# A change to a kernel

A Trainium2 kernel in raw Bass. Each change is traced through the code before it is run; then its result is given, and at the end why.

## The inputs

From the reference program:

~~~python
kernel_name = 'mk_gps_d1_gnn_r8_2e20fa'
~~~

The reference program's inputs, by name, type and shape:

~~~text
x: float32 [12500, 256]
src: int32 [212500]
dst: int32 [212500]
edge_weight: float32 [212500]
L0_gnn_W1: float32 [256, 256]
L0_gnn_b1: float32 [256]
L0_gnn_W2: float32 [256, 256]
L0_gnn_b2: float32 [256]
L0_gnn_eps: float32 [1]
L0_mix_w_qkv: float32 [768, 256, 5]
L0_mix_bn_gamma: float32 [768]
L0_mix_bn_beta: float32 [768]
L0_mix_w_dw: float32 [768, 1, 5]
L0_mix_w_pw: float32 [768, 32, 1]
L0_mix_w_res: float32 [256, 512, 1]
L0_mix_b_res: float32 [256]
L0_ffn_attention_mask: float32 [8, 1, 1, 512]
L0_ffn_wr: float32 [256, 1]
L0_ffn_br: float32 [1]
L0_ffn_w1: float32 [256, 1024]
L0_ffn_b1: float32 [1024]
L0_ffn_w2: float32 [1024, 256]
L0_ffn_b2: float32 [256]
~~~

## The kernel

This version passes the check below. Parts that the changes do not touch are left out, as marked.

~~~python
from contextlib import ExitStack
import numpy as np
import concourse.bass as bass
from concourse import mybir
ALU = mybir.AluOpType
ACT = mybir.ActivationFunctionType
F32 = mybir.dt.float32
I32 = mybir.dt.int32
BF16 = mybir.dt.bfloat16
AX_X = mybir.AxisListType.X
P = 128
D = 256
C = 2
# ... lines 14 to 18 left out
WINDOWS = 4
G = 7
LN_EPS = 1e-5
# ... lines 22 to 27 left out
class Link:
    def __init__(self, eng, sem, per, i):
        self.eng, self.sem, self.per, self.n, self.i = eng, sem, per, 0, i
    def __call__(self, ins):
        self.n += 1
        ins.then_inc(self.sem, 1)
        self.eng.wait_ge(self.sem, self.i * self.per + self.n)
    def close(self):
        assert self.n == self.per, (self.n, self.per)
def build(nc, a, out):
    x, dst, edges = a["x"], a["dst"], a["edges"]
    N, E = x.shape[0], a["n_edges"]
    NT = -(-N // P)
    NS = NT // 2
    LAST = N - (NT - 1) * P
# ... lines 43 to 48 left out
    TOP = N // 2 - 1
# ... lines 50 to 52 left out
    with ExitStack() as ctx:
        def sb(name, shape, dt=F32):
            return ctx.enter_context(nc.sbuf_tensor(name, shape, dt))
        def psum(name, shape, dt=F32):
            return ctx.enter_context(nc.psum_tensor(name, shape, dt))
        def sem(name):
            return ctx.enter_context(nc.semaphore(name))
# ... lines 60 to 66 stand in the diff
        h0T = resident[:, :].rearrange("p (c n) -> p c n", c=C)
        window = [sb(f"window{b}", [P, SLOTS, 3], I32) for b in range(WINDOWS)]
        window_dst = [sb(f"window_dst{b}", [P, SLOTS]) for b in range(WINDOWS)]
        msg = [sb(f"msg{s}", [P, D]) for s in range(RING)]
        sel = [sb(f"sel{s}", [P, P]) for s in range(RING)]
        rem_msg = sb("rem_msg", [P, D])
        rem_sel = sb("rem_sel", [P, P])
        rem_edges = sb("rem_edges", [P, 3], I32)
        rem_dst = sb("rem_dst", [P, 1])
        bounds = sb("bounds", [1, 2 * NT], I32)
        ident = sb("ident", [P, P])
        zeros = sb("zeros", [P, P])
        ones = sb("ones", [P, P])
        below = sb("below", [P, P])
        iota = sb("iota", [P, P])
        tile_col = sb("tile_col", [P, NT])
        wqkvT = sb("wqkvT", [P, C, QC * P])
        mixW = sb("mixW", [P, QC, P])
        wresT = sb("wresT", [P, 4, D])
        w1T = sb("w1T", [P, C, D])
        w2T = sb("w2T", [P, C, D])
        b2_row = sb("b2_row", [P, D])
        bres_row = sb("bres_row", [P, D])
        wr_row = sb("wr_row", [P, D])
        cols = sb("cols", [P, 64])
        b1_col, br_col, eps_col, eps1_col = cols[:, 0:2], cols[:, 2:3], cols[:, 3:4], cols[:, 4:5]
        gam, bet, wdw = cols[:, 8:14], cols[:, 14:20], cols[:, 20:26]
# ... lines 94 to 99 stand in the diff
            n = 1
            for s in shape:
                n *= s
            v = base[:, at:at + n]
            if len(shape) == 2:
                v = v.rearrange("p (a b) -> p a b", b=shape[1])
            if len(shape) == 3:
                v = v.rearrange("p (a b c) -> p a b c", b=shape[1], c=shape[2])
            return v
        banks = [psum(f"bank{b}", [P, 512]) for b in range(5)]
        qkv = psum("qkv", [P, 3, 2, 2, P])
        agg = banks[3:5]
# ... lines 112 to 133 left out
        def tables_load(pool):
# ... lines 135 to 143 left out
            for k in range(2):
                nc.gpsimd.indirect_dma_start(
                    out=border[k][:NT].bitcast(I32), out_offset=None, in_=dst.rearrange("(r j) -> r j", j=P),
                    in_offset=bass.IndirectOffsetOnAxis(ap=lohi_i[:NT, k:k + 1], axis=0)
# ... lines 148 to 248 left out
        def tables_tensor(pe):
            pe.wait_ge(h0T_ready, 4 * G)
            pe.wait_ge(ends_ready, 1)
            for k in range(2):
                nc.tensor.transpose(banks[k][0:EC, 0:P], ends[:, k, :], ident[:, :]).then_inc(ends_turned, 1)
# ... lines 254 to 261 left out
        xlast_clear, s0_ready = sem("xlast_clear"), sem("s0_ready")
        xn_ready, xn_stored = sem("xn_ready"), [sem(f"xn_stored{h}") for h in range(2)]
        ln_in, ln_out, h0_ready = sem("ln_in"), sem("ln_out"), sem("h0_ready")
        h0_turned, h0T_ready, gram_used = sem("h0_turned"), sem("h0T_ready"), sem("gram_used")
# ... lines 266 to 275 left out
        def norm_cols(h):
            pair = [view(st[h], 56 + 16 * q, 2, 8)[:, :, 0:G] for q in range(3)]
            return pair + [st[h][:, 104 + 8 * q:104 + 8 * q + G] for q in range(4)]
        def newton(v, link, y, x_, t):
            link(v.tensor_tensor(t, y, y, ALU.mult))
            link(v.scalar_tensor_tensor(t, t, -0.5, x_, ALU.mult, ALU.mult))
            link(v.scalar_tensor_tensor(y, t, 1.5, y, ALU.add, ALU.mult))
# ... lines 283 to 288 left out
        def norm_sync(sp):
            def load(g, h):
                sp.dma_start(xb[h], node_rows(x, g * G, G)).then_inc(x_landed[h], 16)
            def store(g, h):
                sp.dma_start(node_rows(xn_dram, g * G, G), xnb[h]).then_inc(xn_stored[h], 16)
            load(0, 0)
            load(1, 1)
            with sp.Fori(0, NG // 2 - 2) as u:
                for h in range(2):
                    sp.wait_ge(xn_ready, u * 2 + (h + 1))
                    load(u * 2 + (h + 2), h)
                    store(u * 2 + h, h)
            sp.wait_ge(xn_ready, NG - 3)
            load(NG - 2, 0)
            store(NG - 4, 0)
            sp.wait_ge(xn_ready, NG - 2)
            sp.dma_start(xb[1][:, 0:G - 1], node_rows(x, (NG - 1) * G, G - 1)).then_inc(x_landed[1], 16)
            sp.wait_ge(xlast_clear, 1)
            sp.dma_start(xb[1][0:LAST, G - 1], x[(NT - 1) * P:N, :]).then_inc(x_landed[1], 16)
            store(NG - 3, 1)
            for h in range(2):
                sp.wait_ge(xn_ready, NG - 1 + h)
                store(NG - 2 + h, h)
        stats_ready = sem("stats_ready")
        def norm_vector(dve, stats_turn):
            v = nc.vector
            def step(g, h, landed, before):
                link = Link(dve, norm_link, NORM_LINKS, g)
                stats = view(st[h], 0, G, 6)
                mv = view(st[h], 42, G, 2)
                var, y, t, num, den, ln, s0 = norm_cols(h)
                dve.wait_ge(x_landed[h], landed)
                for k in range(G - 1):
                    v.bn_stats(stats[:, k], xb[h][:, k])
                v.bn_stats(stats[:, G - 1], xb[h][:, G - 1]).then_inc(stats_ready, 1)
                if isinstance(g, int):
                    dve.wait_ge(stats_ready, g + 1)
                else:
                    counted(dve, stats_ready, stats_turn)
# ... lines 328 to 333 stand in the diff
                newton(v, link, y, var, t)
                if before is not None:
                    dve.wait_ge(xn_stored[h], before * 16)
                    dve.wait_ge(h0_ready, before * (2 * G) + (h - 1) * G)
                for k in range(G):
                    ins = v.tensor_scalar(xnb[h][:, k], xb[h][:, k], mv[:, k, 0:1], y[:, 0, k:k + 1],
                                          ALU.subtract, ALU.mult)
# ... lines 341 to 346 stand in the diff
                link(v.tensor_scalar(den, num, -1.0, 1.0, ALU.mult, ALU.add))
                link(v.reciprocal(den, den))
# ... lines 349 to 354 stand in the diff
            step(2, 0, 32, 1)
# ... lines 356 to 368 left out
        def norm_scalar(act):
            turned = act.alloc_register("turned")
            act.reg_mov(turned, 1)
            load_ln_exp(act)
            def rsqrt_table(g, h):
# ... lines 374 to 377 left out
                nc.scalar.activation(y, t, ACT.Exp, scale=-0.5).then_inc(rsqrt_seed, 1)
                link.close()
            def log(g, h):
                num, den, ln, s0 = norm_cols(h)[3:]
                act.wait_ge(ln_in, g + 1)
                nc.scalar.activation(ln, num, ACT.Ln).then_inc(ln_out, 1)
            def scale(g, h, k):
                s0 = norm_cols(h)[6]
                if k == 0:
                    act.wait_ge(s0_ready, g + 1)
                    if not (isinstance(g, int) and g < 2):
                        act.wait_ge(gram_used, g * G - G)
                nc.scalar.activation(hb[h][:, k], xnb[h][:, k], ACT.Copy, scale=s0[:, k:k + 1]).then_inc(h0_ready, 1)
# ... lines 391 to 397 left out
            def step(g, h):
                rsqrt_table(g + 1, 1 - h)
                for k in range(G):
                    copy(g, k)
                    if k == 2:
                        log(g + 1, 1 - h)
                    if k >= G - 3:
                        for m in range(2 * (k - (G - 3)), 2 * (k - (G - 3)) + 2):
                            scale(g + 1, 1 - h, m)
                scale(g + 1, 1 - h, G - 1)
# ... lines 408 to 422 left out
            def step(g, h, first):
                for k in range(G):
                    pe.wait_ge(h0_ready, g * G + (k + 1))
                    if not first:
                        pe.wait_ge(h0T_ready, g * G + (k + 1 - G))
                    for c in range(C):
                        ins = nc.tensor.transpose(turn_bank[k][:, c * P:(c + 1) * P], hb[h][:, k, c * P:(c + 1) * P],
                                                  ident[:, :])
                    ins.then_inc(h0_turned, 1)
                    for c in range(C):
                        ins = nc.tensor.matmul(gram[:, c * D:(c + 1) * D], hb[h][:, k, c * P:(c + 1) * P], hb[h][:, k],
                                               start=False, stop=False, skip_group_check=True)
                    ins.then_inc(gram_used, 1)
# ... lines 436 to 445 left out
        gsb = view(work, 0, C, D)
        gw = view(work, 512, C, QC * P)
        bn_t = view(work, 2048 + 64, 64)
        gram_read, gw_done, gw_read, stat_done, bn_ready = (
            sem("gram_read"), sem("gw_done"), sem("gw_read"), sem("stat_done"), sem("bn_ready"))
        bn_link, bn_var_ready, bn_seed = sem("bn_link"), sem("bn_var_ready"), sem("bn_seed")
        bn_y = bn_t[:, 32:38]
        def bn_scalar(act):
            link = Link(act, act_bn_link, 1, 0)
            act.wait_ge(bn_var_ready, 1)
            link(nc.scalar.activation(bn_t[:, 40:46], bn_t[:, 16:22], ACT.Ln))
            nc.scalar.activation(bn_y, bn_t[:, 40:46], ACT.Exp, scale=-0.5).then_inc(bn_seed, 1)
        act_bn_link = sem("act_bn_link")
# ... lines 459 to 471 stand in the diff
                            ).then_inc(gram_read, 1)
# ... lines 473 to 475 left out
            v.tensor_scalar(eps1_col, eps_col, 1.0, None, ALU.add)
            dve.wait_ge(gw_done, 1)
            for c in range(C):
                v.tensor_tensor(gw[:, c, 0:512], gw_banks[c][0], wqkvT[:, c, 0:512], ALU.mult)
                ins = v.tensor_tensor(gw[:, c, 512:768], gw_banks[c][1], wqkvT[:, c, 512:768], ALU.mult)
            ins.then_inc(gw_read, 1)
            dve.wait_ge(stat_done, 1)
            link(v.tensor_copy(hm, banks[4][:, 8:8 + QC]))
            link(v.tensor_tensor(t1, hm, hm, ALU.mult))
            link(v.tensor_tensor(t1, banks[4][:, 0:QC], t1, ALU.subtract))
            link(v.tensor_scalar(t1, t1, 0.0, LN_EPS, ALU.max, ALU.add))
            v.tensor_copy(t1, t1).then_inc(bn_var_ready, 1)
            dve.wait_ge(bn_seed, 1)
            newton(v, link, bn_y, t1, t2)
            link(v.tensor_tensor(bn_a, bn_y, gam, ALU.mult))
            link(v.tensor_tensor(t2, hm, bn_a, ALU.mult))
            v.tensor_tensor(bn_b, bet, t2, ALU.subtract).then_inc(bn_ready, 1)
            link.close()
        def bn_tensor(pe):
# ... lines 495 to 497 left out
            for c in range(C):
                for part, (o, n) in enumerate(((0, 512), (512, 256))):
                    for b in range(C):
                        ins = nc.tensor.matmul(gw_banks[c][part], gsb[:, b, c * P:(c + 1) * P], wqkvT[:, b, o:o + n],
                                               start=(b == 0), stop=(b == C - 1))
            ins.then_inc(gw_done, 1)
            pe.wait_ge(gw_read, 1)
            for q in range(QC):
                for c in range(C):
                    nc.tensor.matmul(banks[4][:, q:q + 1], gw[:, c, q * P:(q + 1) * P], ones[:, 0:1],
                                     start=(c == 0), stop=(c == C - 1))
                for c in range(C):
# ... lines 510 to 517 stand in the diff
        v_raw = view(work, 3584, 512)
        rq = view(work, 9408, 512)
        om = view(work, 4096, 512)
        outT = view(work, 4608, 4, P)
        ft = [view(work, 5120 + D * h, D) for h in range(2)]
        sup = [view(work, 5632 + D * h, D) for h in range(2)]
        supT = view(work, 6144, C, 2 * P)
# ... lines 525 to 531 stand in the diff
        sq_ft = [view(work, 8832 + P * h, P).bitcast(BF16) for h in range(2)]
        mix_s = [view(work, 9216 + 64 * h, 64) for h in range(2)]
# ... lines 534 to 538 left out
        s_t = [m[:, 8:10] for m in mix_s]
        n3_y = [m[:, 10:11] for m in mix_s]
# ... lines 541 to 548 stand in the diff
        slot_used = sem("slot_used")
        msg_landed = [sem(f"msg_landed{q}") for q in range(RING)]
# ... lines 551 to 561 left out
        s_seed, var2_ready, var2_seed = sem("s_seed"), sem("var2_ready"), sem("var2_seed")
        act_mix_link, act_tail_link = sem("act_mix_link"), sem("act_tail_link")
# ... lines 564 to 573 stand in the diff
        DVE_AT = dict(scale=(4, 9), out=(7, 12), c=(10, 20), ft=(17, 31), sup=(20, 0), n4=0,
                      f=2, combine=(9, 10), rstd=20, tail_out=(20, 27), stage=(2, 20))
        def after(eng, s, v):
            if not (isinstance(v, int) and v <= 0):
                eng.wait_ge(s, v)
# ... lines 579 to 595 stand in the diff
                sp.dma_start(window[t % WINDOWS][:, :, :].rearrange("p k c -> p (k c)"),
                             edges[bass.ds(first * 3, 3 * WIN)].rearrange("(p n) -> p n", p=P)
                             ).then_inc(window_landed[t % WINDOWS], 16)
# ... lines 599 to 623 stand in the diff
                pool.wait_ge(xn_stored[h], 16 * (NG // 2))
# ... lines 625 to 628 left out
            def rem_chunk(t):
                counted(pool, rem_used, rem)
                at_ = pool.snap(rem_at, min_val=0, max_val=3 * E)
                pool.dma_start(rem_edges[:, :], edges[bass.ds(at_, 3 * P)].rearrange("(p n) -> p n", p=P)
# ... lines 633 to 636 left out
                nc.gpsimd.indirect_dma_start(out=rem_msg[:, :], out_offset=None, in_=xn_dram[:, :],
                                             in_offset=bass.IndirectOffsetOnAxis(ap=rem_edges[:, 0:1], axis=0)
# ... lines 639 to 646 left out
            for t in range(NT):
                pool.wait_ge(window_landed[t % WINDOWS], 16 * (t // WINDOWS + 1))
                for k in range(SLOTS):
                    q = (t * SLOTS + k) % RING
                    pool.wait_ge(slot_used, t * SLOTS + k + 1)
                    nc.gpsimd.indirect_dma_start(
                        out=msg[q][:, :], out_offset=None, in_=xn_dram[:, :],
                        in_offset=bass.IndirectOffsetOnAxis(ap=window[t % WINDOWS][:, k, 0:1], axis=0)
# ... lines 655 to 662 left out
        def main_scalar(act):
# ... lines 664 to 670 left out
            def mix_s_seed(i, h, link):
                act.wait_ge(nsq_ready, i * 2 + (h + 1))
                link(s.activation(s_t[h], nsq[h], ACT.Ln, bias=tiny_col))
                s.activation(s_y[h], s_t[h], ACT.Exp, scale=-0.5).then_inc(s_seed, 1)
            def mix_v(i, h, link):
# ... lines 676 to 681 left out
                s.activation(vs, v_in, ACT.Identity, scale=s_col[h], bias=att_eps_col).then_inc(vs_ready, 1)
# ... lines 683 to 685 left out
            def mix_n3(i, h, link):
# ... lines 687 to 689 left out
                s.activation(n3_y[h], n3_t[h], ACT.Exp, scale=-0.5).then_inc(n3_ready, 1)
            def mix_outT(i, h):
                act.wait_ge(om_turned, i * 2 + (h + 1))
                after(act, ft_done, i * 2 + h)
                s.activation(outT.rearrange("p c n -> p (c n)"), banks[OUT_BANK[h]][:, :], ACT.Copy
# ... lines 695 to 698 left out
            def mix_n4_seed(i, link):
                link(mix_n4(i, 1))
                link(s.activation(n4_t, n4sq, ACT.Ln, bias=tiny_col))
                s.activation(n4_y, n4_t, ACT.Exp, scale=-0.5).then_inc(n4_ready, 1)
            def mix_exp(i):
                act.wait_ge(n4c_ready, i + 1)
                s.activation(e4, n4, ACT.Exp, scale=-2.0).then_inc(th_ready, 1)
# ... lines 706 to 717 stand in the diff
                for c in range(C):
                    ins = s.activation(gT[:, c], banks[W1_BANK][:, c * D:(c + 1) * D], ACT.Relu, bias=b1_col[:, c:c + 1])
                ins.then_inc(g1_ready, 1)
            def mix_h2(i, q):
                after(act, s2_done, i * 2)
                act.wait_ge(h1_done, i * 3 + (q + 1))
                for e in range(2):
                    k = 2 * q + e
                    ins = s.activation(h2T[:, k], banks[H1_BANK[q]][:, e * D:(e + 1) * D], ACT.Relu,
                                       scale=bn_a[:, k:k + 1], bias=bn_b[:, k:k + 1])
                ins.then_inc(h2_ready, 1)
            def step(i, j):
                mix = Link(act, act_mix_link, 10, i)
                tail = Link(act, act_tail_link, 3, j)
                if j is not None:
                    mix_n4_seed(j, tail)
                    tail_supT(j, 0)
                    tail_supT(j, 1)
                    mix_exp(j)
                mix_norms(i, 0)
                mix_s_seed(i, 0, mix)
                if j is not None:
                    tail_g1(j)
                mix_v(i, 0, mix)
                mix_norms(i, 1)
                mix_s_seed(i, 1, mix)
                mix_n3(i, 0, mix)
                mix_outT(i, 0)
                mix_v(i, 1, mix)
                if j is not None:
                    tail_var_seed(j, tail)
                    tail.close()
                mix_n4(i, 0)
                last = isinstance(i, int) and i == NS - 1
                if not last:
                    mix_h2(i + 1, 0)
                    mix_h2(i + 1, 1)
                mix_n3(i, 1, mix)
                mix_outT(i, 1)
                mix.close()
# ... lines 758 to 763 stand in the diff
            step(1, 0)
# ... lines 765 to 767 left out
            tail = Link(act, act_tail_link, 3, NS - 1)
# ... lines 769 to 776 left out
        def main_vector(dve, stats_turn):
# ... lines 778 to 820 left out
            def mix_n4(i, link):
                dve.wait_ge(n4_ready, i + 1)
                newton(v, link, n4_y, n4sq, n4_t)
                v.tensor_tensor(n4, n4sq, n4_y, ALU.mult).then_inc(n4c_ready, 1)
            def mix_f(i, link):
# ... lines 826 to 828 left out
                link(v.reciprocal(n4_t, n4_t))
                link(v.tensor_tensor(e4, e4, n4_t, ALU.mult))
# ... lines 831 to 844 stand in the diff
                if isinstance(j, int):
# ... lines 846 to 863 stand in the diff
                mix = Link(dve, mix_link, MIX_LINKS, i)
                tail = Link(dve, tail_link, TAIL_LINKS, j)
                last = isinstance(i, int) and i == NS - 1
                for k in range(STEP_SLOTS):
# ... lines 868 to 875 left out
                    if j is not None:
                        if k == DVE_AT["sup"][1]:
# ... lines 878 to 931 left out
        def main_tensor(pe):
            te = nc.tensor
# ... lines 934 to 979 left out
            def mix_outT(i, j, h):
# ... lines 981 to 985 left out
                for c in range(4):
                    ins = te.transpose(banks[OUT_BANK[h]][:, c * P:(c + 1) * P], om[:, c * P:(c + 1) * P],
                                       ident[:, :])
                ins.then_inc(om_turned, 1)
            def mix_ft(i, j, h):
                pe.wait_ge(outT_ready, i * 2 + (h + 1))
                if h == 0 and j is not None:
                    pe.wait_ge(w2_read, j * 2 + 1)
                if h == 1:
                    if isinstance(i, int) and i == NS - 1:
                        pe.wait_ge(w2_read, j * 2 + 2)
                    else:
                        pe.wait_ge(h2_ready, i * 3 + 4)
                for c in range(4):
# ... lines 1000 to 1008 stand in the diff
            def tail_w1(j):
# ... lines 1010 to 1014 left out
                for m in range(C):
                    for c in range(C):
                        ins = te.matmul(banks[W1_BANK][:, m * D:(m + 1) * D], w1T[:, c, m * P:(m + 1) * P], supT[:, c],
                                        start=(c == 0), stop=(c == C - 1))
                ins.then_inc(w1_done, 1)
            def tail_w2(j, h):
                pe.wait_ge(g1_ready, j + 1)
                for c in range(C):
# ... lines 1023 to 1026 left out
            def step(i, j):
                for k in range(STEP_SLOTS):
                    edge(i, k)
                    if k % SLOTS == SLOTS - 1:
                        end_tile(i, k // SLOTS)
                    if j is not None:
                        for h in range(2):
                            if k == PE_AT["supT"][h]:
                                tail_supT(j, h)
                        if k == PE_AT["w1"]:
                            tail_w1(j)
                        for h in range(2):
                            if k == PE_AT["w2"][h]:
                                tail_w2(j, h)
                    for h in range(2):
                        if k == PE_AT["qkv"][h]:
                            mix_qkv(i, h)
                        if k == PE_AT["outT"][h]:
                            mix_outT(i, j, h)
                        if k == PE_AT["ft"][h]:
                            mix_ft(i, j, h)
                    for q in range(3):
                        if k == PE_AT["h1"][q] and not (isinstance(i, int) and i == NS - 1):
                            mix_h1(i + 1, q)
            pe.wait_ge(bounds_landed, 16)
# ... lines 1052 to 1057 stand in the diff
            step(1, 0)
            for i in range(2, NS - 1):
# ... lines 1060 to 1077 left out
        reach = view(resident, 17200, TRIES, NT)
# ... lines 1079 to 1083 left out
        hot_r = [view(resident, 14400 + G * P * q, G, P) for q in range(2)]
        hot_q = [view(resident, 14400 + 2 * G * P + G * QW * q, G, QW) for q in range(2)]
# ... lines 1086 to 1088 left out
        cnt_ready, tot_done, bit_link, route_link = sem("cnt_ready"), sem("tot_done"), sem("bit_link"), sem("route_link")
# ... lines 1090 to 1095 stand in the diff
            return nc.gpsimd.affine_select(out=dst_ap, in_=src_ap, compare_op=ALU.is_ge, fill=LOWEST, base=N - 1,
                                           pattern=[[-P, NT]], channel_multiplier=-1)
        def route_pool(pool):
# ... lines 1099 to 1101 left out
            nc.gpsimd.iota(p_col, [[0, 1]], base=0, channel_multiplier=1, allow_small_or_imprecise_dtypes=True
                           ).then_inc(route_consts, 1)
            pool.wait_ge(out_ready, 2 * NS)
# ... lines 1105 to 1107 left out
        def ranks(v, link, counts):
            link(v.tensor_copy(pre, counts[:, 0:NT]))
            link(v.tensor_tensor_scan(incl, ones[:, 0:NT], counts[:, P:P + NT], 0.0, ALU.mult, ALU.add))
            link(v.tensor_tensor(pre, pre, incl, ALU.add))
# ... lines 1112 to 1118 stand in the diff
            v.tensor_reduce(cnt, flag, AX_X, ALU.add).then_inc(cnt_ready, 1)
# ... lines 1120 to 1124 left out
            v.tensor_scalar(kcol, cge, float(2 * TOP - N - 1), float(N - TOP + 1), ALU.mult, ALU.add)
# ... lines 1126 to 1128 left out
            def search(turn, first, n):
                step = Link(dve, bit_link, 5, turn)
                values, low = bits[:, bass.ds(first, n)], bits_f[:, bass.ds(first, 1)]
# ... lines 1132 to 1135 left out
                dve.wait_ge(tot_done, turn + 2)
# ... lines 1137 to 1139 left out
                dve.wait_ge(inc_ready, turn + 1)
# ... lines 1141 to 1177 left out
        def route_tensor(pe):
            te = nc.tensor
            pe.wait_ge(cnt_ready, 1)
            pe.wait_ge(w2_read, 2 * NS)
            te.matmul(banks[0][:, 0:1], ones[:, :], cnt, start=True, stop=True).then_inc(tot_done, 1)
            pe.wait_ge(cnt_ready, 2)
            te.matmul(banks[0][:, 0:1], ones[:, :], cnts[:, 0:1], start=True, stop=True).then_inc(tot_done, 1)
            with pe.Fori(0, ROUNDS) as b:
                pe.wait_ge(cnt_ready, b + 3)
                te.matmul(banks[0][:, 0:TRIES], ones[:, :], cnts, start=True, stop=True).then_inc(tot_done, 1)
# ... lines 1188 to 1190 left out
            te.matmul(banks[1][:, P:P + NT], ones[:, :], eq, start=True, stop=True).then_inc(prefix_done, 1)
            pe.wait_ge(sel_set, 1)
            te.matmul(banks[2][:, 0:NT], below[:, :], selm, start=True, stop=True)
            te.matmul(banks[2][:, P:P + NT], ones[:, :], selm, start=True, stop=True).then_inc(prefix2_done, 1)
# ... lines 1195 to 1208 left out
        fw1 = view(resident, 2048, C, HID)
        fw2 = view(resident, 4096, HC, D)
        fb2_row = at(6144, D)
        fb1 = at(6400, HC)
        pairs = [[view(resident, 6912 + 1024 * f + 512 * j, 2, D) for j in range(2)] for f in range(2)]
        xT = [view(resident, 8960 + 512 * f, C, 2 * P) for f in range(2)]
        hT = view(resident, 9984, HC, 2 * P)
        y_row = [[at(at_ + D * j, D) for j in range(2)] for at_ in (12032, 13856)]
        o_row = [[at(12544 + 512 * f + D * j, D) for j in range(2)] for f in range(2)]
        gather_id = [at(13568 + 2 * f, 2).bitcast(I32) for f in range(2)]
# ... lines 1219 to 1224 stand in the diff
            sem("x_turned"), sem("xT_ready"), sem("hid_done"), sem("hid_read"), sem("y_done"), sem("y_read"),
# ... lines 1226 to 1237 left out
        def ffn_pool(pool):
# ... lines 1239 to 1241 left out
            def gather(g, f):
                if isinstance(g, int):
                    pool.wait_ge(ids_staged, g + 1)
                else:
# ... lines 1246 to 1252 stand in the diff
                if isinstance(g, int):
# ... lines 1254 to 1256 left out
            def scatter(f, tiles=2, n=P):
                for j in range(tiles):
# ... lines 1259 to 1267 stand in the diff
            with pool.Fori(0, (GN - 3) // 2) as u:
# ... lines 1269 to 1281 left out
        def ffn_scalar(act):
            s = nc.scalar
            def turned(g, f):
                act.wait_ge(x_turned, g + 1)
                after(act, hid_done, g * 4 - 4)
                s.activation(xT[f].rearrange("p c n -> p (c n)"), banks[0][:, :], ACT.Copy).then_inc(xT_ready, 1)
# ... lines 1288 to 1297 left out
            turned(0, 0)
            for g in range(2):
                hidden(g)
                turned(g + 1, 1 - g)
            with act.Fori(1, GN // 2) as u:
                for f in range(2):
                    hidden(u * 2 + f)
                    turned(u * 2 + (f + 1), 1 - f)
            hidden(GN - 1)
        def ffn_vector(dve):
            v = nc.vector
# ... lines 1309 to 1316 stand in the diff
                v.tensor_scalar(w_sel[f], w_sel[f], br_col, None, ALU.add).then_inc(w_ready, 1)
            def result(g, f):
                dve.wait_ge(y_done, g + 1)
                dve.wait_ge(w_ready, g + 1)
# ... lines 1321 to 1326 left out
                v.tensor_copy(scatter_id[f], ids[:, bass.ds(g * 2, 2)])
                for j in range(2):
                    ins = v.scalar_tensor_tensor(o_row[f][j], y_row[f][j], w_sel[f][:, j:j + 1], pairs[f][j][:, 0],
# ... lines 1330 to 1344 left out
            group(GN - 3, 0)
# ... lines 1346 to 1356 stand in the diff
                        ins = te.transpose(banks[0][:, (c * 2 + j) * P:(c * 2 + j + 1) * P],
                                           pairs[f][j][:, 1, c * P:(c + 1) * P], ident[:, :])
                ins.then_inc(x_turned, 1)
            def hidden(g, f):
                pe.wait_ge(xT_ready, g + 1)
                for q in range(4):
                    after(pe, hid_read, g * 4 + (q - 3))
                    for e in range(2):
                        k = 2 * q + e
                        for c in range(C):
                            ins = te.matmul(hid_banks[q][:, e * D:(e + 1) * D], fw1[:, c, k * P:(k + 1) * P], xT[f][:, c],
                                            start=(c == 0), stop=(c == C - 1))
# ... lines 1369 to 1474 left out
~~~

## The check

Each version is built for the chip and then run in the instruction-level simulator with its race detector on. The run must end, and the outputs must be finite and agree with the reference within bounds. A version can fail by a data race, a semaphore race, a deadlock, NaN or inf, wrong values, a read of memory that it has not written, or a refusal by the build. The simulator fills memory that was never written with NaN and refuses most reads of bytes that still belong to an earlier tile.

## Change 1, to the kernel above

~~~diff
--- before.py
+++ after.py
@@ -60,7 +60,7 @@
         def dram(name, shape, dt=F32):
             return nc.dram_tensor(name, shape, dt, kind="Internal").ap()
         xn_dram = dram("xn_dram", (NT * P, D))
-        pair_dram = dram("pair_dram", (NT * P, 2 * D))
+        token_dram = dram("token_dram", (NT * P, 2))
         tile_ends_dram = dram("tile_ends_dram", (2, EC, P))
         bounds_dram = dram("bounds_dram", (NT, 2), I32)
         resident = sb("resident", [P, C * NT * P])
@@ -94,6 +94,12 @@
         bn_a, bn_b = cols[:, 26:32], cols[:, 32:38]
         att_eps_col, tiny_col = cols[:, 38:39], cols[:, 39:40]
         h0_sums = sb("h0_sums", [P, C, NT])
+        node_mean = sb("node_mean", [P, NT])
+        node_std = sb("node_std", [P, NT])
+        node_inv = sb("node_inv", [P, NT])
+        out_mv = sb("out_mv", [P, NT, 2])
+        out_y = sb("out_y", [P, NT])
+        token = sb("token", [P, NT, 2])
         route_w = sb("route_w", [P, NT])
         work = sb("work", [P, 11072])
         def view(base, at, *shape):
@@ -328,6 +334,7 @@
                 for k in range(G - 1):
                     v.bn_aggr(mv[:, k], stats[:, k])
                 link(v.bn_aggr(mv[:, G - 1], stats[:, G - 1]))
+                v.tensor_copy(node_mean[:, bass.ds(g * G, G)], mv[:, :, 0])
                 v.tensor_scalar(var[:, 0], mv[:, :, 1], LN_EPS, None, ALU.add)
                 v.tensor_scalar(var[:, 1], mv[:, :, 1], TINY, None, ALU.add).then_inc(var_ready, 1)
                 dve.wait_ge(rsqrt_seed, g + 1)
@@ -341,6 +348,7 @@
                 ins.then_inc(xn_ready, 1)
                 v.tensor_tensor(t[:, 0], var[:, 1], y[:, 1], ALU.mult)
                 link(v.tensor_tensor(t[:, 1], var[:, 0], y[:, 0], ALU.mult))
+                v.tensor_copy(node_std[:, bass.ds(g * G, G)], t[:, 1])
                 v.scalar_tensor_tensor(num, t[:, 0], float(D) ** 0.5, y[:, 0], ALU.mult, ALU.mult)
                 link(v.scalar_tensor_tensor(s0, t[:, 1], float(D) ** -0.5, y[:, 1], ALU.mult, ALU.mult))
                 link(v.tensor_scalar(num, num, 1e-15, BALL, ALU.max, ALU.min))
@@ -349,6 +357,8 @@
                 v.scalar_tensor_tensor(num, num, 1.0, den, ALU.add, ALU.mult).then_inc(ln_in, 1)
                 dve.wait_ge(ln_out, g + 1)
                 v.scalar_tensor_tensor(s0, ln, 0.5, s0, ALU.mult, ALU.mult).then_inc(s0_ready, 1)
+                dve.wait_ge(s0_ready, g + 1)
+                v.tensor_copy(node_inv[:, bass.ds(g * G, G)], s0)
                 link.close()
             step(0, 0, 16, None)
             step(1, 1, 16, None)
@@ -459,13 +469,15 @@
         gw_banks = [[banks[0][:, :], banks[1][:, 0:D]], [banks[2][:, :], banks[3][:, 0:D]]]
         def bn_vector(dve):
             v = nc.vector
-            link = Link(dve, bn_link, 10, 0)
+            link = Link(dve, bn_link, 11, 0)
             mean, hm, t1, t2 = bn_t[:, 0:2], bn_t[:, 8:14], bn_t[:, 16:22], bn_t[:, 24:30]
             for h in range(2):
                 dve.wait_ge(xn_stored[h], 16 * (NG // 2))
             dve.wait_ge(h0T_ready, NT)
             dve.wait_ge(gram_used, NT)
+            v.tensor_scalar(node_inv[:, :], node_inv[:, :], 1e-30, None, ALU.max)
             link(v.tensor_reduce(mean, h0_sums[:, :, :], AX_X, ALU.add))
+            link(v.reciprocal(node_inv[:, :], node_inv[:, :]))
             v.tensor_scalar(mean, mean, 1.0 / N, None, ALU.mult)
             dve.wait_ge(gram_done, 1)
             v.tensor_scalar(gsb[:, :, :], gram.rearrange("p (c d) -> p c d", c=C), 1.0 / N, None, ALU.mult
@@ -510,8 +522,7 @@
                     ins = nc.tensor.matmul(banks[4][:, 8 + q:9 + q], wqkvT[:, c, q * P:(q + 1) * P],
                                            bn_t[:, c:c + 1], start=(c == 0), stop=(c == C - 1))
             ins.then_inc(stat_done, 1)
-        xin = [view(work, D * h, D) for h in range(2)]
-        xnin = [view(work, 512 + D * h, D) for h in range(2)]
+        xn_row = [[view(work, 512 * turn + D * h, D) for h in range(2)] for turn in range(2)]
         h2T = view(work, 1024, QC, 2 * P)
         rk = view(work, 2560, 512)
         vs = view(work, 3072, 512)
@@ -525,7 +536,8 @@
         gT = view(work, 6656, C, 2 * P)
         u_row = view(work, 7168, D)
         x2b = [view(work, 7424 + D * h, D) for h in range(2)]
-        pair = [view(work, 7936, 2, D), view(work, 10176, 2, D)]
+        base = view(work, 7936, 2, D)
+        x3 = view(work, 10176, 2, D)
         sq_ts = view(work, 8448, QC * P).bitcast(BF16)
         sq_t = view(work, 10688, QC * P // 2).bitcast(BF16).rearrange("p (k c) -> p k c", c=P)
         sq_om = view(work, 8448, D).bitcast(BF16)
@@ -541,8 +553,11 @@
         n3_t = [m[:, 11:12] for m in mix_s]
         pair_s = view(work, 9344, 64)
         n4sq, n4_y, n4_t, n4, e4, f4 = (pair_s[:, 2 * q:2 * q + 2] for q in range(6))
-        tail_mv = view(pair_s, 16, 2, 2)
-        tail_var, tail_y, tail_t, tail_acc = (pair_s[:, 20 + 2 * q:22 + 2 * q] for q in range(4))
+        tail_var, tail_t, tail_acc = (pair_s[:, 20 + 2 * q:22 + 2 * q] for q in range(3))
+        def tail_mv(j):
+            return out_mv[:, 2 * j:2 * j + 2]
+        def tail_y(j):
+            return out_y[:, 2 * j:2 * j + 2]
         f_col = [f4[:, h:h + 1] for h in range(2)]
         tail_stats = [pair_s[:, 32 + 6 * h:38 + 6 * h] for h in range(2)]
         sumk = [m[:, 16:32] for m in mix_s]
@@ -564,10 +579,8 @@
         sup_ready, sup_turned, supT_ready = sem("sup_ready"), sem("sup_turned"), sem("supT_ready")
         w1_done, g1_ready, w2_done, w2_read = sem("w1_done"), sem("g1_ready"), sem("w2_done"), sem("w2_read")
         out_ready = sem("out_ready")
-        xin_landed = [sem(f"xin_landed{h}") for h in range(2)]
-        xnin_landed = [sem(f"xnin_landed{h}") for h in range(2)]
-        pair_stored = [sem(f"pair_stored{h}") for h in range(2)]
-        base_stored = [sem(f"base_stored{h}") for h in range(2)]
+        first_turned, row_ready = sem("first_turned"), sem("row_ready")
+        base_stored = sem("base_stored")
         mix_link, tail_link = sem("mix_link"), sem("tail_link")
         H1_BANK, OUT_BANK, FT_BANK, SUP_BANK, W1_BANK, W2_BANK = (1, 0, 0), (0, 2), (2, 1), (2, 1), 0, (2, 1)
         PE_AT = dict(supT=(0, 1), qkv=(1, 8), w1=4, w2=(7, 7), outT=(9, 26), ft=(15, 28), h1=(15, 21, 34))
@@ -579,17 +592,14 @@
         def row_range(t, first, n):
             return t[bass.ds(first, n), :] if not isinstance(first, int) else t[first:first + n, :]
         def main_sync(sp):
-            def load_xn(i, h):
-                after(sp, sup_ready, i * 2 + (h - 1))
-                sp.dma_start(xnin[h], row_range(xn_dram, i * (2 * P) + h * P, P)).then_inc(xnin_landed[h], 16)
-            def load_x(j, h, n=P):
-                after(sp, out_ready, j * 2)
-                sp.dma_start(xin[h][:n], row_range(x, j * (2 * P) + h * P, n)).then_inc(xin_landed[h], 16)
-            def store(j, h, n=P):
-                sp.wait_ge(out_ready, j * 2 + (h + 1))
-                sp.dma_start(row_range(pair_dram, j * (2 * P) + h * P, P), pair[h].rearrange("p a d -> p (a d)")
-                             ).then_inc(pair_stored[h], 16)
-                sp.dma_start(row_range(out, j * (2 * P) + h * P, n), pair[h][:n, 0]).then_inc(base_stored[h], 16)
+            def store(j):
+                sp.wait_ge(out_ready, 2 * j + 2)
+                if j < NS - 1:
+                    sp.dma_start(out[2 * j * P:2 * (j + 1) * P].rearrange("(t p) d -> p t d", p=P), base
+                                 ).then_inc(base_stored, 16)
+                else:
+                    sp.dma_start(out[(NT - 2) * P:(NT - 1) * P], base[:, 0]).then_inc(base_stored, 16)
+                    sp.dma_start(out[(NT - 1) * P:N], base[:LAST, 1]).then_inc(base_stored, 16)
             def load_window(t):
                 first = sp.value_load(bounds[0:1, 2 * t:2 * t + 1], min_val=0, max_val=ET * P)
                 after(sp, slot_used, RING + (t - WINDOWS + 1) * SLOTS)
@@ -599,25 +609,14 @@
             sp.wait_ge(bounds_landed, 16)
             for t in range(4):
                 load_window(t)
-            sp.wait_ge(bn_ready, 1)
-            load_xn(0, 0)
-            load_xn(0, 1)
-            def step(i):
-                load_xn(i, 0)
-                load_x(i - 1, 0)
-                load_xn(i, 1)
-                load_x(i - 1, 1)
+            for i in range(1, NS):
                 if i + 1 < NS:
                     load_window(2 * i + 2)
                     load_window(2 * i + 3)
-                store(i - 1, 0)
-                store(i - 1, 1)
-            for i in range(1, NS):
-                step(i)
-            load_x(NS - 1, 0)
-            load_x(NS - 1, 1, LAST)
-            store(NS - 1, 0)
-            store(NS - 1, 1, LAST)
+                store(i - 1)
+            store(NS - 1)
+            sp.wait_ge(token_ready, 1)
+            sp.dma_start(token_dram.rearrange("(t p) k -> p t k", p=P), token[:, :, :]).then_inc(token_stored, 16)
         def main_pool(pool):
             pool.wait_ge(bounds_landed, 16)
             for h in range(2):
@@ -706,12 +705,17 @@
             def tail_var_seed(j, link):
                 act.wait_ge(var2_ready, j + 1)
                 link(s.activation(tail_t, tail_var, ACT.Ln))
-                s.activation(tail_y, tail_t, ACT.Exp, scale=-0.5).then_inc(var2_seed, 1)
+                s.activation(tail_y(j), tail_t, ACT.Exp, scale=-0.5).then_inc(var2_seed, 1)
+            def take_row(i, h, turned):
+                s.activation(xn_row[i % 2][h], turned, ACT.Copy, scale=node_inv[:, 2 * i + h:2 * i + h + 1]
+                             ).then_inc(row_ready, 1)
             def tail_supT(j, h):
                 act.wait_ge(sup_turned, j * 2 + (h + 1))
                 after(act, w1_done, j)
                 s.activation(supT[:, :, h * P:(h + 1) * P], banks[SUP_BANK[h]][:, 0:D].rearrange("p (c n) -> p c n", c=C),
                              ACT.Copy).then_inc(supT_ready, 1)
+                if j + 1 < NS:
+                    take_row(j + 1, h, banks[SUP_BANK[h]][:, D:2 * D])
             def tail_g1(j):
                 act.wait_ge(w1_done, j + 1)
                 after(act, w2_done, j * 2)
@@ -758,6 +762,9 @@
                 if not last:
                     mix_h2(i + 1, 2)
             act.wait_ge(bn_ready, 1)
+            act.wait_ge(first_turned, 1)
+            for h in range(2):
+                take_row(0, h, banks[2][:, h * D:(h + 1) * D])
             for q in range(3):
                 mix_h2(0, q)
             step(0, None)
@@ -831,14 +838,15 @@
                 link(v.scalar_tensor_tensor(f4, e4, BALL, n4_y, ALU.min, ALU.mult))
             def take_sup(i, h):
                 dve.wait_ge(agg_done, i * 2 + (h + 1))
-                dve.wait_ge(xnin_landed[h], i * 16 + 16)
+                dve.wait_ge(row_ready, i * 2 + (h + 1))
                 after(dve, sup_turned, i * 2 + (h - 1))
-                v.scalar_tensor_tensor(sup[h], xnin[h], eps1_col, agg[h][:, 0:D], ALU.mult, ALU.add
+                v.scalar_tensor_tensor(sup[h], xn_row[i % 2][h], eps1_col, agg[h][:, 0:D], ALU.mult, ALU.add
                                        ).then_inc(sup_ready, 1)
             def combine(j, h, link):
                 dve.wait_ge(w2_done, j * 2 + (h + 1))
-                dve.wait_ge(xin_landed[h], j * 16 + 16)
-                v.tensor_tensor(u_row, xin[h], banks[W2_BANK[h]][:, 0:D], ALU.add).then_inc(w2_read, 1)
+                t = 2 * j + h
+                v.scalar_tensor_tensor(u_row, xn_row[j % 2][h], node_std[:, t:t + 1], banks[W2_BANK[h]][:, 0:D],
+                                       ALU.mult, ALU.add).then_inc(w2_read, 1)
                 dve.wait_ge(w2_read, j * 2 + (h + 1))
                 link(v.scalar_tensor_tensor(x2b[h], ft[h], f_col[h], u_row, ALU.mult, ALU.add))
                 v.bn_stats(tail_stats[h], x2b[h]).then_inc(stats_ready, 1)
@@ -846,18 +854,18 @@
                     dve.wait_ge(stats_ready, NG + 2 * j + h + 1)
                 else:
                     counted(dve, stats_ready, stats_turn)
-                link(v.bn_aggr(tail_mv[:, h], tail_stats[h]))
+                link(v.bn_aggr(tail_mv(j)[:, h], tail_stats[h]))
             def tail_variance(j):
-                v.tensor_scalar(tail_var, tail_mv[:, :, 1], LN_EPS, None, ALU.add).then_inc(var2_ready, 1)
+                v.tensor_scalar(tail_var, tail_mv(j)[:, :, 1], LN_EPS, None, ALU.add).then_inc(var2_ready, 1)
             def tail_rstd(j, link):
                 dve.wait_ge(var2_seed, j + 1)
-                newton(v, link, tail_y, tail_var, tail_t)
+                newton(v, link, tail_y(j), tail_var, tail_t)
             def tail_out(j, h, link):
-                after(dve, pair_stored[h], j * 16)
-                after(dve, base_stored[h], j * 16)
-                link(v.tensor_scalar(pair[h][:, 1], x2b[h], tail_mv[:, h, 0:1], tail_y[:, h:h + 1], ALU.subtract, ALU.mult))
-                v.tensor_tensor_reduce(u_row, pair[h][:, 1], wr_row[:, :], 1.0, 0.0, ALU.mult, ALU.add, tail_acc[:, h:h + 1])
-                link(v.tensor_tensor(pair[h][:, 0], x2b[h], pair[h][:, 1], ALU.add))
+                after(dve, base_stored, j * 16)
+                t = 2 * j + h
+                link(v.tensor_scalar(x3[:, h], x2b[h], out_mv[:, t, 0:1], out_y[:, t:t + 1], ALU.subtract, ALU.mult))
+                v.tensor_tensor_reduce(u_row, x3[:, h], wr_row[:, :], 1.0, 0.0, ALU.mult, ALU.add, tail_acc[:, h:h + 1])
+                link(v.scalar_tensor_tensor(base[:, h], x2b[h], node_mean[:, t:t + 1], x3[:, h], ALU.add, ALU.add))
                 v.tensor_scalar(route_w[:, bass.ds(j * 2 + h, 1)], tail_acc[:, h:h + 1], br_col, None, ALU.add
                                 ).then_inc(out_ready, 1)
             def step(i, j):
@@ -1000,9 +1008,16 @@
                     ins = te.matmul(banks[FT_BANK[h]][:, 0:D], outT[:, c], wresT[:, c],
                                     start=(c == 0), stop=(c == 3))
                 ins.then_inc(ft_done, 1)
+            def turn_row(i, h, to):
+                t = 2 * i + h
+                for c in range(C):
+                    ins = te.transpose(to[:, c * P:(c + 1) * P], h0T[:, c, t * P:(t + 1) * P], ident[:, :])
+                return ins
             def tail_supT(j, h):
                 pe.wait_ge(sup_ready, j * 2 + (h + 1))
                 pe.wait_ge(ft_read if h else outT_ready, j * 2 + 2)
+                if j + 1 < NS:
+                    turn_row(j + 1, h, banks[SUP_BANK[h]][:, D:2 * D])
                 for c in range(C):
                     ins = te.transpose(banks[SUP_BANK[h]][:, c * P:(c + 1) * P], sup[h][:, c * P:(c + 1) * P], ident[:, :])
                 ins.then_inc(sup_turned, 1)
@@ -1052,6 +1067,8 @@
             pe.wait_ge(bn_ready, 1)
             te.matmul(agg[0][:, 0:1], zeros[:, :], zeros[:, 0:1], start=True, stop=True).then_inc(slot_used, RING)
             te.matmul(agg[0][:, 0:1], zeros[:, :], zeros[:, 0:1], start=True, stop=True).then_inc(rem_used, 1)
+            turn_row(0, 0, banks[2][:, 0:D])
+            turn_row(0, 1, banks[2][:, D:2 * D]).then_inc(first_turned, 1)
             for q in range(3):
                 mix_h1(0, q)
             step(0, None)
@@ -1090,6 +1107,7 @@
         mask_ready, prefix_done, sel_set, prefix2_done = (
             sem("mask_ready"), sem("prefix_done"), sem("sel_set"), sem("prefix2_done"))
         inc_ready = sem("inc_ready")
+        token_ready, token_stored = sem("token_ready"), sem("token_stored")
         hot_link = sem("hot_link")
         hot_ready, hot_used, ids_done, ids_ready = sem("hot_ready"), sem("hot_used"), sem("ids_done"), sem("ids_ready")
         def only_nodes(pool, dst_ap, src_ap):
@@ -1112,7 +1130,11 @@
             link(v.tensor_tensor(pre, pre, counts[:, P:P + NT], ALU.subtract))
         def route_vector(dve):
             v = nc.vector
-            link = Link(dve, route_link, 20, 0)
+            link = Link(dve, route_link, 22, 0)
+            link(v.tensor_scalar(token[:, :, 1], out_y[:, :], 1.0, None, ALU.add))
+            link(v.reciprocal(token[:, :, 1], token[:, :, 1]))
+            v.tensor_tensor(token[:, :, 0], out_mv[:, :, 0], node_mean[:, :], ALU.add)
+            v.tensor_tensor(token[:, :, 1], token[:, :, 1], out_y[:, :], ALU.mult).then_inc(token_ready, 1)
             dve.wait_ge(wm_ready, 1)
             dve.wait_ge(route_consts, 1)
             link(v.tensor_scalar(flag, wm, 0.0, None, ALU.is_ge))
@@ -1219,6 +1241,7 @@
         scatter_id = [at(13572 + 2 * f, 2).bitcast(I32) for f in range(2)]
         w_sel = [at(13576 + 2 * f, 2) for f in range(2)]
         w_dump = at(13600, D)
+        sel_mk = [view(resident, 13856 + 512 + 4 * f, 2, 2) for f in range(2)]
         ffn_params = sem("ffn_params")
         ids_staged, pair_landed = sem("ids_staged"), [sem(f"pair_landed{f}") for f in range(2)]
         x_turned, xT_ready, hid_done, hid_read, y_done, y_read, y_ready = (
@@ -1246,7 +1269,11 @@
                     counted(pool, ids_staged, stage)
                 for j in range(2):
                     nc.gpsimd.indirect_dma_start(
-                        out=pairs[f][j].rearrange("p a d -> p (a d)"), out_offset=None, in_=pair_dram[:, :],
+                        out=pairs[f][j][:, 0], out_offset=None, in_=out[:, :],
+                        in_offset=bass.IndirectOffsetOnAxis(ap=gather_id[f][:, j:j + 1], axis=0)
+                    ).then_inc(pair_landed[f], 16)
+                    nc.gpsimd.indirect_dma_start(
+                        out=sel_mk[f][:, j], out_offset=None, in_=token_dram[:, :],
                         in_offset=bass.IndirectOffsetOnAxis(ap=gather_id[f][:, j:j + 1], axis=0)
                     ).then_inc(pair_landed[f], 16)
             def finished(g):
@@ -1259,9 +1286,8 @@
                     nc.gpsimd.indirect_dma_start(
                         out=out[:, :], out_offset=bass.IndirectOffsetOnAxis(ap=scatter_id[f][:n, j:j + 1], axis=0),
                         in_=o_row[f][j][:n], in_offset=None).then_inc(scattered[f], 16)
-            for h in range(2):
-                pool.wait_ge(pair_stored[h], 16 * NS)
-                pool.wait_ge(base_stored[h], 16 * NS)
+            pool.wait_ge(base_stored, 16 * NS + 16)
+            pool.wait_ge(token_stored, 16)
             gather(0, 0)
             gather(1, 1)
             pool.reg_mov(stage, 3)
@@ -1309,8 +1335,13 @@
             def stage(g, f):
                 v.tensor_copy(gather_id[f], ids[:, bass.ds(g * 2, 2)]).then_inc(ids_staged, 1)
             def weigh(g, f):
-                dve.wait_ge(pair_landed[f], g * 16 + (32 - 16 * f))
+                dve.wait_ge(pair_landed[f], g * 32 + (64 - 32 * f))
                 link = Link(dve, w_link, 2, g)
+                for j in range(2):
+                    ins = v.tensor_scalar(pairs[f][j][:, 1], pairs[f][j][:, 0], sel_mk[f][:, j, 0:1], sel_mk[f][:, j, 1:2],
+                                          ALU.subtract, ALU.mult)
+                ins.then_inc(normed, 1)
+                dve.wait_ge(normed, g + 1)
                 for j in range(2):
                     link(v.tensor_tensor_reduce(w_dump, pairs[f][j][:, 1], wr_row[:, :], 1.0, 0.0, ALU.mult, ALU.add,
                                                 w_sel[f][:, j:j + 1]))
@@ -1346,11 +1377,11 @@
             weigh(GN - 1, 0)
             result(GN - 2, 1)
             result(GN - 1, 0)
-        w_ready = sem("w_ready")
+        w_ready, normed = sem("w_ready"), sem("normed")
         def ffn_tensor(pe):
             te = nc.tensor
             def turn(g, f):
-                pe.wait_ge(pair_landed[f], g * 16 + (32 - 16 * f))
+                pe.wait_ge(normed, g + 1)
                 after(pe, xT_ready, g)
                 for c in range(C):
                     for j in range(2):
~~~

### Trace

1. The diff in order.
 - `pair_dram` becomes `token_dram` (NT*P,2).
 - SBUF gains `node_mean/std/inv`, `out_mv`, `out_y`, `token`.
 - `norm_vector` gets three copies and a wait on `s0_ready`.
 - `bn_vector` inverts `node_inv`, and its link count goes 10→11.
 - `xin/xnin` become `xn_row[2][2]`, and `pair` becomes `base` and `x3`.
 - `tail_mv/tail_y` become slices of kept arrays.
 - The sync engine drops the x/xn loads and stores two tiles at once on `base_stored`.
 - ACT gains `take_row`. PE gains `turn_row` into columns D:2D of banks 2 and 1.
 - `combine`, `tail_out` and `take_sup` change sources.
 - Route builds `token`, link count 20→22.
 - The FFN gathers from `out` and `token_dram`; `sel_mk` and `normed` are new.

2. Algebra. `t[:, 1]` is (var+eps)·rsqrt, the standard deviation, so x = xn·std + mean. `combine` leaves the mean out. LayerNorm of x2b is unchanged by a per-row shift, so x3 is the same, and `base` adds `node_mean` back. With m = out mean + node mean, base − m = (x2−m)(1+y), so x3 = (base−m)·y/(1+y). `token` holds exactly m and y/(1+y). The values agree.

3. Can the reconstruction of xn produce NaN? hb = xnb·s0, and h0T holds its transpose. `node_inv` is max(s0,1e-30) inverted, at most 1e30. For a zero padding row, 0·1e30 is 0. Other rows have an ordinary s0. Finite.

4. Ordering in the norm phase. The `node_mean` copy follows `link(bn_aggr)`. The `node_std` copy follows the link on `t[:, 1]`. The `node_inv` copy waits `s0_ready >= g+1`, which DVE itself has just raised. The later step that reuses s0 is behind these on DVE. In `bn_vector` the max precedes a linked reduce, so its completion is covered by the in-order DVE queue before the linked reciprocal. The added links are one (11) and two (22), matching the constants. `combine` and `tail_out` keep their link counts.

5. First rows. PE passes `bn_ready`, writes banks[2] 0:512 and raises `first_turned`. Earlier contents of banks[2] (gw) were read before `gw_read`, hence before `bn_ready`. ACT waits `bn_ready` and `first_turned`, then writes `xn_row[0]`. Its bytes, work 0..511, were gsb, read before `gw_done`; work 512..1023 were gw, read before `stat_done`. The next writer of bank 2 is `mix_ft(0,·,0)`, which waits `outT_ready`, raised by ACT after both takes. Ordered.

6. Steady state, step(2,1). PE at k=0 waits `sup_ready 3` and `outT_ready 4`, then writes bank 2 upper, then lower, then raises `sup_turned` to 3. The upper half last held outT of h=1, whose ACT read raised `outT_ready`. For h=1, bank 1 upper last held h1, and `mix_ft` h=1 waited for h2_ready; `ft_read 4` covers the lower half. ACT copies supT, then takes rows (2,0) and (2,1). Could PE write bank 2 or 1 while ACT still reads the upper half? w1 goes to bank 0. w2 waits `g1_ready`, raised by ACT later than both takes in its strict FIFO. Closed.

7. Reuse of `xn_row`. `take_row(2,·)` overwrites tile pair 0's rows. `combine(0,·)` ran at DVE slots 9 and 10 of step 1, before `take_sup(1,0)` at slot 20. That raised `sup_ready 3`, then `sup_turned 3`, then ACT. For (2,1) the chain passes through a later `sup_ready`. `take_sup(1,1)` at slot 0 of step 2 reads `xn_row[1][1]`, a different buffer. At the end, j+1<NS is false for j=NS−1, so `row_ready` ends at 2·NS, the last count awaited.

8. Does anything overwrite `resident` before the last `turn_row(NS-1,1)`, at k=1 of the last step? This is a later h0T reader than `mix_h1`. Pool's last slot wait needs PE progress to within RING slots of the end, and DVE and SP reach their later phases after the final tail. The FFN weight loads are in left-out lines, so no failure is shown there, but this remains a risk.

9. Stores. For j=0, `out_ready 2` leads to one DMA, `base_stored` 16. `tail_out(1)` waits 16 and `tail_out(NS-1)` waits 16(NS−1). The last store adds 32, giving 16·NS+16, exactly pool's wait. The removed `bn_ready` wait on SP guarded only loads into `work`; window loads have their own `slot_used` wait and the stores have `out_ready`. No cycle: windows 2i+2 and 2i+3 are requested before `store(i-1)`.

10. Token. DVE finishes the reciprocal through a link, writes column 0, then column 1 with the increment. The in-order queue covers both. SP stores it, and pool waits `token_stored 16`.

11. FFN counts. Each gather issues four DMAs, so 64. f=0: g=0 waits 64, g=2 waits 128, by g·32+64. f=1: g=1 waits 64, g=3 waits 128. Correct. `normed` rises once per group and both DVE and PE wait g+1. Deadlock? The final order is `weigh(GN-1)` before `result(GN-2)`, so DVE supplies `normed` ahead of the result that would depend on PE's next turn. `sel_mk` occupies 14368..14375, after `y_row[1]` ends at 14368 and before `hot_r` at 14400. Its refill follows the same `finished` guard as `pairs`.

12. Gather against scatter: both now touch `out`, possibly in flight together. Selected nodes are distinct, so their rows are disjoint. A padded last group would read some repeated row, likely node 0, whose scatter belongs to an early group and is passed through `scattered` before buffer reuse; the id padding is in left-out lines. The two scatters per group were already unordered on disjoint rows of `out`, so region-wide treatment would have been visible. The Trainium skill's DMA page says nothing orders such DMAs, so disjoint rows are the protection.

13. Forecast. No printed chain breaks. The riskiest new access is the gather from `out` beside scatters to it, closed by distinct node ids; next is the ACT read of banks 2/1 upper, closed by `g1_ready`. A pass is expected, with a data race as the remaining danger.

Verdict before the run: it passes the check (chance of passing: 73 in 100).

### Result

The version failed with a data race.

~~~text
RaceCondition: Single-core race (core 0)
READ(node_inv) without proper synchronization with prior op WRITE(node_inv) which is DVE instruction #565, but this READ is only synchronized with DVE instructions through #564.
Prior Instruction I-19509 : DVE TensorCopy wait:S[s0_ready]>=14 out=[dt.float32@node_inv_set+91:[[98, 128], [1, 7]]] in=[dt.float32@work_set+11030:[[11072, 128], [1, 7]]] 
Current Instruction I-19514 : DVE TensorScalarPtr wait:S[gram_used]>=98 out=[dt.float32@node_inv_set:[[98, 128], [1, 98]]] in=[dt.float32@node_inv_set:[[98, 128], [1, 98]], 0.000000000000000000000000000001] op0=AluOpType.max reverse0=False op1=AluOpType.bypass reverse1=False apply_transpose=False is_tensor_scalar_addr=False is_scalar_tensor_tensor=False is_tensor_tensor_scan=False negate_second_output=False 
~~~

## Trying a fix

The message names DVE #565, the `tensor_copy` of `s0` into `node_inv[91:98]` in norm step 13, and the `max` in `bn_vector`, which reads all 98 columns while synchronized only through #564. The copy's own wait, `s0_ready` >= 14, covers the product before it, and the copy raises nothing. `gram_used` >= 98 leads back through ACT to that same product. The added max therefore reads a result whose completion no wait covers; queue order does not supply it. A repair must put a completion wait or an explicit drain between copy and max. Moving the max behind `link(v.tensor_reduce(...))` does so without a new semaphore: the reduce follows the copy on DVE. The max then needs a link of its own before the reciprocal, so the link total becomes 12. The `node_mean` and `node_std` copies already have later awaited DVE increments.

~~~diff
--- before.py
+++ after.py
@@ -470,5 +470,5 @@
         def bn_vector(dve):
             v = nc.vector
-            link = Link(dve, bn_link, 11, 0)
+            link = Link(dve, bn_link, 12, 0)
             mean, hm, t1, t2 = bn_t[:, 0:2], bn_t[:, 8:14], bn_t[:, 16:22], bn_t[:, 24:30]
             for h in range(2):
@@ -476,6 +476,6 @@
             dve.wait_ge(h0T_ready, NT)
             dve.wait_ge(gram_used, NT)
-            v.tensor_scalar(node_inv[:, :], node_inv[:, :], 1e-30, None, ALU.max)
             link(v.tensor_reduce(mean, h0_sums[:, :, :], AX_X, ALU.add))
+            link(v.tensor_scalar(node_inv[:, :], node_inv[:, :], 1e-30, None, ALU.max))
             link(v.reciprocal(node_inv[:, :], node_inv[:, :]))
             v.tensor_scalar(mean, mean, 1.0 / N, None, ALU.mult)
~~~

The linked reduce cannot be awaited before the copy ahead of it has finished, so the max reads completed columns, and its own link covers the reciprocal. The count rises by exactly one, to 12, and no semaphore is added. The first fault stopped the run early, so later parts are untested: mainly the gathers from `out` beside scatters to it, whose padded ids are in left-out lines, and the left-out loads into `resident`. Those keep the estimate moderate. Chance of passing: 66 in 100.

The patched version passed the check.

The pass confirms that `link(v.tensor_reduce(...))` ahead of the max closes the reported race, and that 12 links are counted right; the patched version was not run on a chip. The patch cures the fault and keeps the whole change. It adds one Vector wait after the max. An increment on the `node_inv` copy, awaited in `bn_vector`, would be another place. The pass shows no fault in the `out` gathers or the left-out `resident` loads.

## Why change 1 failed

The deciding rule is that a wait proves an engine only up to the instruction that raised the increment at the start of its chain. The Trainium skill's VectorE page adds that, in the same-engine reads after write it measured on trn2, a semaphore or one intervening DVE op each removed the stale read.

Before the change the multiply that raises `s0_ready` was the last Vector write of a norm step, so waits tracing back to it covered every Vector write of that step.

The page measured stale reads between consecutive ops with no semaphore. Here the max also waits for ACT and PE work begun after `s0_ready`, which probably outlasts a seven-column copy but guarantees nothing. Harm on a chip is unclear; not run.

The trace in hindsight. Step 4 went wrong. It said "the max precedes a linked reduce, so its completion is covered", which tests only the reciprocal's read. The max's own read of the last group's copy was not tested. The step also noted the wait on `s0_ready` that DVE "has just raised", without noticing that the increment stands before the copy and so cannot cover it.

The printed code pointed to this: after the copy come `link.close()`, which asserts a count, then in `bn_vector` waits on `xn_stored`, `h0T_ready` and `gram_used`, then the max. Lines 356 to 368, which follow the printed norm steps, are left out; the message shows that they supply no wait that covers the copy.

Step 13's "No printed chain breaks" was therefore false. It also ranked the gather from `out` as riskiest; the patched version keeps that gather and passes. Step 12's claim that early scatters are passed through `scattered` rested on unprinted lines. The counts in steps 9 and 11, and the column range of `sel_mk`, recount correctly.

To carry over. When a trailing Vector write is added after the increment that other engines wait for, trace the waits before its first reader in the next phase back to the exact DVE instruction they prove. A chain that starts one instruction earlier does not cover the write.
